# A change to a kernel

A Trainium2 kernel in Tile for eight cores. Each change is traced through the code before it is run; then its result is given, and at the end why.

## The reference

~~~python
import numpy as np
import jax
import jax.numpy as jnp
def _softmax(x, axis=-1):
    return jax.nn.softmax(x, axis=axis)
def _gelu(x):
    return jax.nn.gelu(x, approximate=True)
def _silu(x):
    return jax.nn.silu(x)
def _sigmoid(x):
    return jax.nn.sigmoid(x)
def _layernorm(x, axis=-1, eps=1e-05):
    m = jnp.mean(x, axis=axis, keepdims=True)
    v = jnp.var(x, axis=axis, keepdims=True)
    return (x - m) / jnp.sqrt(v + eps)
def _scatter_add(tgt, idx, src, axis=0):
    return tgt.at[idx].add(src)
def _segment_sum(src, seg, n):
    return jax.ops.segment_sum(src, seg, n)
kernel_name = 'mk_xattn_seq_d1_seqx_r4_71cd49'
def setup_float32(seed: int=0):
    np.random.seed(seed)
    _w = jnp.asarray
    def _rec_inputs():
        import jax
        import jax.numpy as jnp
        _rk = jax.random.key(0)
        x = -0.000125 + 0.9999 * jax.random.normal(jax.random.fold_in(_rk, 1), (16, 112, 512), jnp.float32)
        _lenS = 112 - jax.random.randint(jax.random.fold_in(_rk, 7), (16,), 0, max(1, 112 // 4) + 1, jnp.int32)
        _lenS2 = 375 - jax.random.randint(jax.random.fold_in(_rk, 8), (16,), 0, max(1, 375 // 4) + 1, jnp.int32)
        _ctx_1024P = jax.random.normal(jax.random.fold_in(_rk, 11), (16, 16, 256), jnp.float32)
        _ctx_1024c = jax.random.dirichlet(jax.random.fold_in(_rk, 511), 0.3 * jnp.ones((16,), jnp.float32), (16, 375))
        _ctx_1024t = jnp.einsum('bsk,bkd->bsd', _ctx_1024c, _ctx_1024P)
        _ctx_1024t = _ctx_1024t * jax.lax.rsqrt(jnp.mean(jnp.square(_ctx_1024t)) + 1e-12) * 0.953939
        ctx_1024 = 4.13588e-05 + 0.999923 * (_ctx_1024t + 0.3 * jax.random.normal(jax.random.fold_in(_rk, 611), (16, 375, 256), jnp.float32))
        return (x, ctx_1024)
    x, ctx_1024 = _rec_inputs()
    def _L0_xattn_setup():
        import jax, jax.numpy as jnp
        import numpy as np
        EPS = 1e-06
        def _rmsnorm(x, w):
            var = jnp.mean(jnp.square(x), axis=-1, keepdims=True)
            return x * jax.lax.rsqrt(var + EPS) * w
        key = jax.random.key(0)
        ks = jax.random.split(key, 6)
        B, N, M = (4, 1024, 512)
        d_model, memory_dim = (512, 256)
        hidden_states = jax.random.normal(ks[0], (B, N, d_model), dtype=jnp.float32)
        memory = jax.random.normal(ks[1], (B, M, memory_dim), dtype=jnp.float32)
        W_mem = jax.random.normal(ks[2], (d_model, memory_dim), dtype=jnp.float32) / np.sqrt(memory_dim)
        W_gate = jax.random.normal(ks[3], (d_model, 2 * d_model), dtype=jnp.float32) / np.sqrt(2 * d_model)
        b_gate = jax.random.normal(ks[4], (d_model,), dtype=jnp.float32) * 0.01
        norm_w = jnp.ones((d_model,), dtype=jnp.float32)
        return {'hidden_states': hidden_states, 'memory': memory, 'W_mem': W_mem, 'W_gate': W_gate, 'b_gate': b_gate, 'norm_w': norm_w}
    _L0_xattn_all = _L0_xattn_setup()
    _L0_xattn_in = {k: v for k, v in _L0_xattn_all.items() if k in ('W_mem', 'W_gate', 'b_gate', 'norm_w')}
    del _L0_xattn_all
    return {'x': x, 'ctx_1024': ctx_1024, 'L0_xattn_W_mem': _L0_xattn_in['W_mem'], 'L0_xattn_W_gate': _L0_xattn_in['W_gate'], 'L0_xattn_b_gate': _L0_xattn_in['b_gate'], 'L0_xattn_norm_w': _L0_xattn_in['norm_w']}
def reference_float32(x, ctx_1024, L0_xattn_W_mem, L0_xattn_W_gate, L0_xattn_b_gate, L0_xattn_norm_w):
    import jax
    import jax.numpy as jnp
    def _L0_xattn_ref(hidden_states, memory, W_mem, W_gate, b_gate, norm_w):
        import jax, jax.numpy as jnp
        import numpy as np
        EPS = 1e-06
        def _rmsnorm(x, w):
            var = jnp.mean(jnp.square(x), axis=-1, keepdims=True)
            return x * jax.lax.rsqrt(var + EPS) * w
        D = hidden_states.shape[-1]
        memory_proj = jnp.einsum('bme,de->bmd', memory, W_mem)
        scores = jnp.einsum('bnd,bmd->bnm', hidden_states, memory_proj) / jnp.sqrt(jnp.float32(D))
        attn = jax.nn.softmax(scores, axis=-1)
        memory_context = jnp.einsum('bnm,bmd->bnd', attn, memory_proj)
        gate_input = jnp.concatenate([hidden_states, memory_context], axis=-1)
        gate = jax.nn.sigmoid(jnp.einsum('bnf,df->bnd', gate_input, W_gate) + b_gate)
        fused = hidden_states + gate * memory_context
        return _rmsnorm(fused, norm_w)
    x = _L0_xattn_ref(x, ctx_1024, L0_xattn_W_mem, L0_xattn_W_gate, L0_xattn_b_gate, L0_xattn_norm_w)
    return x
_drawn_inputs = setup_float32
def setup_float32(seed=0):
    import zlib
    import numpy as np
    out = dict(_drawn_inputs(seed))
    spreads = {'L0_xattn_norm_w': (1.0, 0.2)}
    factors = {'L0_xattn_b_gate': 50.776}
    for name, (base, spread) in spreads.items():
        noise = np.random.default_rng([zlib.crc32(name.encode()), seed]).standard_normal(out[name].shape)
        drawn = base * np.exp(spread * noise) if base else spread * noise
        out[name] = jnp.asarray(drawn.astype(out[name].dtype))
    for name, factor in factors.items():
        out[name] = (out[name] * factor).astype(out[name].dtype)
    return out
def setup_inputs():
    return {k: jnp.asarray(v).astype(jnp.bfloat16) for k, v in setup_float32(0).items()}
def reference(**inputs):
    out = reference_float32(**{k: v.astype(jnp.float32) for k, v in inputs.items()})
    return jax.tree.map(lambda v: v.astype(jnp.bfloat16), out)
~~~

## The kernel

This version passes the check below.

~~~python
from concourse import mybir
from concourse.libnrt import (
    CoreAddress,
    get_dma_mask_from_physical,
    logical_to_physical_core_id,
)
AF = mybir.ActivationFunctionType
ALU = mybir.AluOpType
AX = mybir.AxisListType
BF = mybir.dt.bfloat16
F32 = mybir.dt.float32
I32 = mybir.dt.int32
SP = mybir.EngineType.SP
POOL = mybir.EngineType.Pool
PE = mybir.EngineType.PE
ACT = mybir.EngineType.Activation
DVE = mybir.EngineType.DVE
NB = 2
N = 112
D = 512
E = 256
M = 375
MP = 125
MT = 3
EPS = 1e-6
FS = D // 8
def input_shard_spec():
    axes = ("core_a", "core_b", "hbm")
    return {
        "x": (axes, None, None),
        "ctx_1024": (axes, None, None),
        "L0_xattn_W_gate": (axes, None),
    }
def kernel(tc, ins, outs):
    nc = tc.nc
    x, mem = ins["x"], ins["ctx_1024"]
    w, wg = ins["L0_xattn_W_mem"], ins["L0_xattn_W_gate"]
    bg, nw = ins["L0_xattn_b_gate"], ins["L0_xattn_norm_w"]
    out = outs[0]
    groups = [list(range(8))]
    with tc.sbuf_pool(name="sb", bufs=1) as sb, tc.psum_pool(name="ps", bufs=1) as ps:
        xn = [sb.tile([N, D], BF, name=f"xn{b}") for b in range(NB)]
        wn = [sb.tile([128, 2, E], BF, name=f"wn{i}") for i in range(2)]
        mn = [sb.tile([MP, MT, E], BF, name=f"mn{b}") for b in range(NB)]
        wgs = sb.tile([FS, 2 * D], BF, name="wgs")
        bgb = sb.tile([N, D], BF, name="bgb")
        nwb = sb.tile([N, D], BF, name="nwb")
        ident = sb.tile([128, 128], BF, name="ident")
        zer = sb.tile([128, D], BF, name="zer")
        epst = sb.tile([128, 1], F32, name="epst")
        mhalf = sb.tile([N, 1], F32, name="mhalf")
        junk = sb.tile([128, 1], F32, name="junk")
        nc.vector.memset(zer[:], 0.0)
        mv = mem.rearrange("b (p t) e -> p b t e", t=MT)
        wv = w.rearrange("(k p) e -> p k e", p=128)
        nc.sync.dma_start(out=xn[0][:], in_=x[0])
        nc.sync.dma_start(out=mn[0][:], in_=mv[:, 0])
        nc.sync.dma_start(out=wn[0][:], in_=wv[:, 0:2])
        nc.sync.dma_start(out=wn[1][:], in_=wv[:, 2:4])
        nc.sync.dma_start(out=wgs[:], in_=wg[:, :])
        nc.sync.dma_start(
            out=bgb[:], in_=bg.rearrange("(o f) -> o f", o=1).broadcast_to([N, D])
        )
        nc.sync.dma_start(out=xn[1][:], in_=x[1])
        nc.sync.dma_start(out=mn[1][:], in_=mv[:, 1])
        nc.sync.dma_start(
            out=nwb[:], in_=nw.rearrange("(o f) -> o f", o=1).broadcast_to([N, D])
        )
        nc.gpsimd.memset(ident[:], 1.0)
        nc.gpsimd.affine_select(
            out=ident[:], in_=ident[:], pattern=[[-1, 128]],
            compare_op=ALU.is_equal, fill=0.0, base=0, channel_multiplier=1,
        )
        nc.vector.memset(epst[:], EPS)
        nc.gpsimd.memset(mhalf[:], -0.5)
        recv = sb.tile([N, 7, NB, D], BF, name="recv")
        mine = [sb.tile([N, D], BF, name=f"mine{b}") for b in range(NB)]
        xT = [sb.tile([128, 4, N], BF, name=f"xT{b}") for b in range(NB)]
        qT = [sb.tile([128, 2, N], BF, name=f"qT{b}") for b in range(NB)]
        mT = [sb.tile([128, 2, M], BF, name=f"mT{b}") for b in range(NB)]
        wT = sb.tile([128, 2, D], BF, name="wT")
        w2T = sb.tile([128, 4, FS], BF, name="w2T")
        part1 = [sb.tile([128, 2, FS], BF, name=f"part1{i}") for i in range(2)]
        partg = sb.tile([128, 2, FS], BF, name="partg")
        full1 = [sb.tile([128, 8, 2, FS], BF, name=f"full1{i}") for i in range(2)]
        fullg = sb.tile([128, 8, 2, FS], BF, name="fullg")
        PT = [sb.tile([MP, MT, N], BF, name=f"PT{b}") for b in range(NB)]
        PTl = sb.tile([MP, N], BF, name="PTl")
        cT = [sb.tile([128, 2, N], BF, name=f"cT{b}") for b in range(NB)]
        def tp():
            return ps.tile([128, 1024], BF, name="tp", tag="tp", bufs=3)
        def mm(shape, name):
            return ps.tile(shape, F32, name=name, tag="mm", bufs=2)
        H = D // 2
        halves = (slice(0, H), slice(H, D))
        g0 = [ps.tile([N, D], F32, name=f"gt0{h}") for h in range(2)]
        g1 = ps.tile([N, D], F32, name="gt1")
        gt = (
            ((halves[0], g0[0][:, 0:H]), (halves[1], g0[1][:, 0:H])),
            ((halves[0], g1[:, 0:H]), (halves[1], g0[0][:, 0:H])),
        )
        def warm(b, n=D):
            nc.tensor.matmul(
                (g0[0], g1, g0[1])[b][:, 0:n], lhsT=zer[:, 0:N], rhs=zer[:, 0:n], start=True, stop=False,
                skip_group_check=True,
            )
        def x_tr(b):
            pt = tp()
            for k in range(4):
                nc.tensor.transpose(
                    pt[:, k * N : (k + 1) * N], xn[b][:, k * 128 : (k + 1) * 128],
                    ident[0:N, 0:N],
                )
            src = pt[:, 0 : 4 * N].rearrange("p (k n) -> p k n", k=4)
            if b == 0:
                for ks in (slice(0, 2), slice(2, 4)):
                    nc.vector.tensor_copy(out=xT[b][:, ks], in_=src[:, ks])
            else:
                nc.vector.tensor_copy(out=xT[b][:], in_=src)
        def q_mm(b):
            qp = (
                mm([128, 2, N], "qp") if b == 0
                else ps.tile([128, 2, N], F32, name="qq", tag="tp", bufs=3)
            )
            for i in range(2):
                for et in range(2):
                    for j in range(2):
                        k = 2 * i + j
                        nc.tensor.matmul(
                            qp[:, et, :], lhsT=wn[i][:, j, et * 128 : (et + 1) * 128],
                            rhs=xT[b][:, k], start=(k == 0 and et == 0),
                            stop=(k == 3 and et == 1), skip_group_check=True,
                        )
            if b == 0:
                nc.vector.tensor_scalar_mul(qT[b][:], qp[:], float(D) ** -0.5)
            else:
                nc.scalar.mul(qT[b][:], qp[:], float(D) ** -0.5)
        def m_tr(b):
            for ets in ((0,), (1,)) if b == 0 else ((0, 1),):
                pt = tp()
                for et in ets:
                    for t in range(MT):
                        nc.tensor.transpose(
                            pt[:, et * 384 + t * 128 : et * 384 + t * 128 + MP],
                            mn[b][:, t, et * 128 : (et + 1) * 128], ident[0:MP, 0:MP],
                        )
                lo, hi = ets[0], ets[-1] + 1
                dst = mT[b][:, lo:hi].rearrange("p e (t m) -> p e t m", t=MT)
                src = pt[:, 0:768].rearrange("p (e t m) -> p e t m", e=2, t=MT)
                yield lambda: nc.vector.tensor_copy(
                    out=dst, in_=src[:, lo:hi, :, 0:MP]
                )
        def w_tr(et):
            pt = tp()
            for k in range(4):
                nc.tensor.transpose(
                    pt[:, k * 128 : (k + 1) * 128],
                    wn[k // 2][:, k % 2, et * 128 : (et + 1) * 128], ident[:],
                )
            return lambda: nc.scalar.mul(wT[:, et, :], pt[:, 0:D], 0.5)
        def wg_tr():
            pt = tp()
            for c in range(8):
                nc.tensor.transpose(
                    pt[:, c * FS : (c + 1) * FS], wgs[:, c * 128 : (c + 1) * 128],
                    ident[0:FS, 0:FS],
                )
            src = pt[:, 0 : 8 * FS].rearrange("p (c f) -> p c f", c=8)
            for i in range(2):
                nc.scalar.copy(part1[i][:], src[:, 2 * i : 2 * i + 2])
            nc.scalar.copy(w2T[:], src[:, 4:8])
        def g_mm():
            gp = mm([128, 2, FS], "gp")
            for et in range(2):
                for k in range(4):
                    nc.tensor.matmul(
                        gp[:, et, :], lhsT=wn[k // 2][:, k % 2, et * 128 : (et + 1) * 128],
                        rhs=w2T[:, k, :], start=(k == 0), stop=(k == 3),
                    )
            nc.scalar.copy(partg[:], gp[:])
        sps, dgs, Ps = {}, {}, {}
        def s_mm(b):
            sps[b] = mm([N, M], "sp")
            for et in range(2):
                nc.tensor.matmul(
                    sps[b][:], lhsT=qT[b][:, et, :], rhs=mT[b][:, et, :],
                    start=(et == 0), stop=(et == 1),
                )
        nmx = [sb.tile([N, 1], F32, name=f"nmx{b}") for b in range(NB)]
        rs = [sb.tile([N, 1], F32, name=f"rs{b}") for b in range(NB)]
        ssum = [sb.tile([N, 1], F32, name=f"ssum{b}") for b in range(NB)]
        def smax(b):
            nc.vector.reduce_max(nmx[b][:], sps[b][:], axis=AX.X, negate=True)
        def sexp(b):
            Ps[b] = sb.tile([N, M], BF, name=f"P{b}")
            nc.scalar.activation(
                Ps[b][:], sps[b][:], AF.Exp, bias=nmx[b][:], scale=1.0,
                accum_out=ssum[b][:],
            )
        def sdiag(b):
            nc.vector.reciprocal(rs[b][:], ssum[b][:])
            dgs[b] = sb.tile([N, N], BF, name=f"dg{b}")
            nc.vector.tensor_scalar_mul(dgs[b][:], ident[0:N, 0:N], rs[b][:])
        def pt_of(b, t):
            return PTl[:] if (b, t) == (0, 2) else PT[b][:, t, :]
        def p_tr(b):
            pp = mm([MP, MT, N], "pp")
            last = ps.tile([MP, N], F32, name="pl", tag="tp", bufs=3) if b == 0 else None
            for t in range(MT):
                nc.tensor.matmul(
                    last[:] if (b, t) == (0, 2) else pp[:, t, :],
                    lhsT=Ps[b][:, t * MP : (t + 1) * MP], rhs=dgs[b][:],
                    start=True, stop=True,
                )
            if b == 0:
                nc.vector.tensor_copy(out=PT[b][:, 0:2], in_=pp[:, 0:2])
                nc.scalar.copy(PTl[:], last[:])
            else:
                nc.scalar.copy(PT[b][:], pp[:])
        def c_mm(b):
            for et in range(2):
                cp = (
                    mm([128, N], "cp") if et == 0
                    else ps.tile([128, N], F32, name="cq", tag="tp", bufs=3)
                )
                for t in range(MT):
                    nc.tensor.matmul(
                        cp[:], lhsT=mn[b][:, t, et * 128 : (et + 1) * 128],
                        rhs=pt_of(b, t), start=(t == 0), stop=(t == MT - 1),
                    )
                nc.scalar.copy(cT[b][:, et, :], cp[:])
        def bias(b, i=0):
            c, g = gt[b][i]
            if b != i:
                nc.vector.tensor_copy(out=g, in_=bgb[:, c])
            else:
                nc.scalar.copy(g, bgb[:, c])
        def gx_mm(b, ks=range(4), sel=(0, 1)):
            for k in ks:
                for c, g in (gt[b][i] for i in sel):
                    nc.tensor.matmul(
                        g, lhsT=xT[b][:, k, :],
                        rhs=full1[k // 2][:, c.start // FS : c.stop // FS, k % 2, :],
                        start=False, stop=False, skip_group_check=True,
                    )
        cxs = ([], [])
        def gate_mm(b, i):
            c, g = gt[b][i]
            for et in range(2):
                nc.tensor.matmul(
                    g, lhsT=cT[b][:, et, :],
                    rhs=fullg[:, c.start // FS : c.stop // FS, et, :],
                    start=False, stop=(et == 1), skip_group_check=True,
                )
        def cx_mm(b, i):
            cx = ps.tile([N, D], F32, name=f"cx{b}", tag="tp", bufs=3)[:, 0:H]
            cxs[b].append(cx)
            for et in range(2):
                nc.tensor.matmul(
                    cx, lhsT=cT[b][:, et, :], rhs=wT[:, et, halves[i]],
                    start=(et == 0), stop=(et == 1),
                )
        th = [sb.tile([N, D], BF, name=f"th{b}") for b in range(NB)]
        gc = [sb.tile([N, D], BF, name=f"gc{b}") for b in range(NB)]
        fu = [sb.tile([N, D], BF, name=f"fu{b}") for b in range(NB)]
        fw = [sb.tile([N, D], BF, name=f"fw{b}") for b in range(NB)]
        sq = [sb.tile([N, D], BF, name=f"sq{b}") for b in range(NB)]
        def tanh(b, i):
            nc.scalar.activation(th[b][:, halves[i]], gt[b][i][1], AF.Tanh, scale=0.5)
        def mix(b, i):
            h = halves[i]
            nc.vector.scalar_tensor_tensor(
                gc[b][:, h], th[b][:, h], 1.0, cxs[b][i], op0=ALU.add, op1=ALU.mult
            )
        def addx(b, i):
            h = halves[i]
            nc.vector.tensor_add(fu[b][:, h], gc[b][:, h], xn[b][:, h])
        ms = sb.tile([N, 1], F32, name="ms")
        rr0 = sb.tile([N, 1], F32, name="rr0")
        def norm_pool():
            nc.vector.tensor_tensor_reduce(
                sq[0][:], fu[0][:], fu[0][:], 1.0 / D, EPS, ALU.mult, ALU.add, ms[:],
            )
            nc.gpsimd.tensor_tensor(rr0[:], ms[:], mhalf[:], op=ALU.pow)
            nc.vector.tensor_mul(fw[0][:], fu[0][:], nwb[:])
        def last0():
            nc.vector.tensor_scalar_mul(mine[0][:], fw[0][:], rr0[:])
        def norm_act(b):
            ss = [sb.tile([N, 1], F32, name=f"ss{b}{i}") for i in range(2)]
            nc.scalar.activation(
                sq[b][:, halves[0]], fu[b][:, halves[0]], AF.Square,
                scale=float(D) ** -0.5, accum_out=ss[0][:],
            )
            nc.vector.tensor_tensor_reduce(
                sq[b][:, halves[1]], fu[b][:, halves[1]], fu[b][:, halves[1]],
                1.0 / D, EPS, ALU.mult, ALU.add, ss[1][:],
            )
            nc.vector.tensor_mul(fw[b][:], fu[b][:], nwb[:])
            rr = sb.tile([N, 1], F32, name=f"rr{b}")
            nc.scalar.activation(
                rr[:], ss[1][:], AF.Abs_reciprocal_sqrt, scale=1.0, bias=ss[0][:]
            )
            nc.vector.tensor_scalar_mul(mine[b][:], fw[b][:], rr[:])
        with tc.manual_schedule(engines={PE, ACT, DVE}):
            nc.scalar.activation(junk[:], epst[:], AF.Exp)
            for i in range(4):
                warm(i % 3)
            x_tr(0)
            warm(0, 256)
            for ev in m_tr(0):
                ev()
            q_mm(0)
            bias(0, 0)
            bias(0, 1)
            wg_tr()
            s_mm(0)
            smax(0)
            w_tr(0)()
            x_tr(1)
            (ev_m1,) = m_tr(1)
            sexp(0)
            ev_m1()
            g_mm()
            pieces = ((full1[0], part1[0]), (full1[1], part1[1]), (fullg, partg))
            with tc.collective(
                replica_groups=groups, shared_outs=[p[0][:] for p in pieces], sems=3
            ) as cg:
                for i, (dst, src) in enumerate(pieces):
                    cg.remote_dma_broadcast_einops(
                        dst[:].rearrange("p r c f -> p r (c f)"),
                        src[:].rearrange("p c f -> p (c f)"),
                        remote_sem=cg.sems[i], repeat="R p f -> S p R f",
                    )
                for i, (dst, src) in enumerate(pieces):
                    cg.wait_inc(cg.sems[i], 16, acquire=[dst[:]])
            q_mm(1)
            gx_mm(0, (0,))
            sdiag(0)
            ev_w1 = w_tr(1)
            p_tr(0)
            ev_w1()
            s_mm(1)
            smax(1)
            gx_mm(0, (1,))
            c_mm(0)
            bias(1, 0)
            sexp(1)
            gx_mm(0, (2, 3))
            gate_mm(0, 0)
            cx_mm(0, 0)
            gate_mm(0, 1)
            cx_mm(0, 1)
            tanh(0, 0)
            tanh(0, 1)
            sdiag(1)
            bias(1, 1)
            p_tr(1)
            gx_mm(1, sel=(0,))
            gx_mm(1, (0,), sel=(1,))
            c_mm(1)
            gx_mm(1, (1, 2, 3), sel=(1,))
            for i in range(2):
                gate_mm(1, i)
                cx_mm(1, i)
            for i in range(2):
                mix(0, i)
            for i in range(2):
                addx(0, i)
            for i in range(2):
                tanh(1, i)
            nc.scalar.activation(junk[:], epst[:], AF.Abs_reciprocal_sqrt)
            norm_pool()
            last0()
            for i in range(2):
                mix(1, i)
            for i in range(2):
                addx(1, i)
            norm_act(1)
        parts = (
            (range(1, 2), range(2, 5, 2), range(5, 7), range(3, 4), range(7, 8)),
            (range(1, 2), range(2, 5, 2), range(5, 7), range(3, 4), range(7, 8)),
        )
        base = (0, len(parts[0]))
        with tc.collective(
            replica_groups=groups, shared_outs=[recv[:]], sems=sum(map(len, parts))
        ) as cc:
            ov = out.rearrange("(r b) n d -> n r b d", b=NB)
            for arm in tc.SwitchCoreId([POOL, SP], n=128):
                rank = arm.logical % 8
                root = arm.logical - rank
                rp = logical_to_physical_core_id(root)
                addr = CoreAddress.from_physical(rp)
                def mask_of(r):
                    return get_dma_mask_from_physical(
                        logical_to_physical_core_id(root + r), rp
                    )
                if rank == 0:
                    cc.wait_entry_barrier(synchronizes=[recv[:]])
                    nc.sync.dma_start(out=ov[:, 0, 0], in_=mine[0][:])
                    for b in range(NB):
                        for g, part in enumerate(parts[b]):
                            rows = slice(part.start, part.stop, part.step)
                            slots = slice(part.start - 1, part.stop - 1, part.step)
                            if b == 0 and 7 in part:
                                nc.sync.dma_start(out=ov[:, 0, 1], in_=mine[1][:])
                            inc = sum(mask_of(r).bit_count() for r in part)
                            cc.wait_inc(
                                cc.sems[base[b] + g], inc,
                                acquire=[recv[:, slots, b, :]],
                            )
                            nc.sync.dma_start(
                                out=ov[:, rows, b], in_=recv[:, slots, b, :]
                            )
                else:
                    for b in range(NB):
                        g = [rank in part for part in parts[b]].index(True)
                        cc.remote_dma(
                            recv[:, rank - 1, b, :], mine[b][:],
                            remote_sem=cc.sems[base[b] + g],
                            pid=addr.pnc, routing_id=addr.rid,
                            dma_engine_mask=mask_of(rank),
                        )
~~~

## The check

Each version is built for the chip and then run in the instruction-level simulator with its race detector on. The run must end, and the outputs must be finite and agree with the reference within bounds. A version can fail by a data race, a semaphore race, a deadlock, NaN or inf, wrong values, a read of memory that it has not written, or a refusal by the build. The simulator fills memory that was never written with NaN and refuses most reads of bytes that still belong to an earlier tile. Tile gives a tile its slot at its first write; tiles of one tag take their slots in the order in which the code first writes them, while other ready work may be reordered; a deadlock over slots is found when the kernel is built.

## Change 1, to the kernel above

~~~diff
--- before.py
+++ after.py
@@ -63,9 +63,9 @@
         )
         nc.sync.dma_start(out=xn[1][:], in_=x[1])
         nc.sync.dma_start(out=mn[1][:], in_=mv[:, 1])
-        nc.sync.dma_start(
-            out=nwb[:], in_=nw.rearrange("(o f) -> o f", o=1).broadcast_to([N, D])
-        )
+        nwv = nw.rearrange("(o f) -> o f", o=1).broadcast_to([N, D])
+        for lo, hi in ((0, 40), (40, 80), (80, N)):
+            nc.sync.dma_start(out=nwb[lo:hi], in_=nwv[lo:hi])
         nc.gpsimd.memset(ident[:], 1.0)
         nc.gpsimd.affine_select(
             out=ident[:], in_=ident[:], pattern=[[-1, 128]],
@@ -97,7 +97,7 @@
         g1 = ps.tile([N, D], F32, name="gt1")
         gt = (
             ((halves[0], g0[0][:, 0:H]), (halves[1], g0[1][:, 0:H])),
-            ((halves[0], g1[:, 0:H]), (halves[1], g0[0][:, 0:H])),
+            ((halves[0], g1[:, 0:H]), (halves[1], g0[0][:, H:D])),
         )
         def warm(b, n=D):
             nc.tensor.matmul(
@@ -231,10 +231,12 @@
                 nc.scalar.copy(cT[b][:, et, :], cp[:])
         def bias(b, i=0):
             c, g = gt[b][i]
-            if b != i:
+            if b == i == 0:
+                nc.vector.tensor_copy(out=g0[0][:], in_=bgb[:])
+            elif b == 0:
+                nc.scalar.copy(g, bgb[:, c])
+            else:
                 nc.vector.tensor_copy(out=g, in_=bgb[:, c])
-            else:
-                nc.scalar.copy(g, bgb[:, c])
         def gx_mm(b, ks=range(4), sel=(0, 1)):
             for k in ks:
                 for c, g in (gt[b][i] for i in sel):
@@ -276,11 +278,20 @@
             h = halves[i]
             nc.vector.tensor_add(fu[b][:, h], gc[b][:, h], xn[b][:, h])
         ms = sb.tile([N, 1], F32, name="ms")
+        junkw = sb.tile([N, H], BF, name="junkw")
         rr0 = sb.tile([N, 1], F32, name="rr0")
+        ss00 = sb.tile([N, 1], F32, name="ss00")
+        def square0():
+            nc.scalar.activation(
+                junkw[:], fu[0][:, 0:H], AF.Square,
+                scale=float(D) ** -0.5, accum_out=ss00[:],
+            )
         def norm_pool():
             nc.vector.tensor_tensor_reduce(
-                sq[0][:], fu[0][:], fu[0][:], 1.0 / D, EPS, ALU.mult, ALU.add, ms[:],
-            )
+                sq[0][:, halves[1]], fu[0][:, halves[1]], fu[0][:, halves[1]],
+                1.0 / D, EPS, ALU.mult, ALU.add, ms[:],
+            )
+            nc.gpsimd.tensor_tensor(ms[:], ms[:], ss00[:], op=ALU.add)
             nc.gpsimd.tensor_tensor(rr0[:], ms[:], mhalf[:], op=ALU.pow)
             nc.vector.tensor_mul(fw[0][:], fu[0][:], nwb[:])
         def last0():
@@ -306,7 +317,7 @@
             for i in range(4):
                 warm(i % 3)
             x_tr(0)
-            warm(0, 256)
+            warm(2, 256)
             for ev in m_tr(0):
                 ev()
             q_mm(0)
@@ -347,25 +358,26 @@
             sexp(1)
             gx_mm(0, (2, 3))
             gate_mm(0, 0)
+            gate_mm(0, 1)
             cx_mm(0, 0)
-            gate_mm(0, 1)
             cx_mm(0, 1)
             tanh(0, 0)
             tanh(0, 1)
             sdiag(1)
-            bias(1, 1)
             p_tr(1)
+            mix(0, 0)
+            mix(0, 1)
+            addx(0, 0)
+            square0()
+            addx(0, 1)
             gx_mm(1, sel=(0,))
             gx_mm(1, (0,), sel=(1,))
             c_mm(1)
             gx_mm(1, (1, 2, 3), sel=(1,))
             for i in range(2):
                 gate_mm(1, i)
+            for i in range(2):
                 cx_mm(1, i)
-            for i in range(2):
-                mix(0, i)
-            for i in range(2):
-                addx(0, i)
             for i in range(2):
                 tanh(1, i)
             nc.scalar.activation(junk[:], epst[:], AF.Abs_reciprocal_sqrt)
~~~

### Trace

1. The hunks, in order.
- `nwb` load: one DMA becomes three, for partitions 0:40, 40:80 and 80:112, on the SP queue.
- `gt[1][1]`: its accumulator moves from `g0[0][:, 0:H]` to `g0[0][:, H:D]`, same PSUM bank, columns 256:512.
- `bias`: (0,0) becomes a Vector copy of all 512 columns into `g0[0]`; (0,1) moves to Scalar; (1,0) stays on Vector.
- New SBUF tiles `junkw` [112,256] bf16 and `ss00` [112,1] fp32; new `square0`; `norm_pool` reduces half 1 only and adds `ss00` on GpSimd.
- `warm(0, 256)` becomes `warm(2, 256)`, on the bank of `g0[1]`.
- Schedule: `gate_mm(0, 1)` goes before `cx_mm(0, 0)`; `bias(1, 1)` is removed; `mix(0,*)`, `addx(0,*)` and `square0` come before batch 1's gate; `cx_mm(1,*)` goes after both `gate_mm(1,*)`.

2. `nwb`. The ranges (0,40), (40,80), (80,112) cover 112 rows with no gap or overlap. Both sides have the same row count, and the source is a step-0 row broadcast, which a DMA source may be. By the Trainium skill's DMA page the slowest dims 40, 40 and 32 give 10, 10 and 16 engines; the sequencer fills each count up to 16, so each DMA still signals fully. The readers are `tensor_mul(fw[b][:], fu[b][:], nwb[:])`; they touch all three regions, so Tile makes them depend on three writes. Input loads go from 9 to 11, and their semaphores are Tile's to assign. Closed.

3. has_written bits of `g0[0]`. Do columns 256:512 have set bits when batch 1 accumulates there with `start=False`? The loop `warm(i % 3)` for i = 0..3 hits `g0[0]`, `g1`, `g0[1]`, `g0[0]`, each with n=512 and `start=True`. The last write to `g0[0]` therefore sets the bits of all 512 columns, over four quadrants since 112 rounds up to 128. The old `warm(0, 256)` would have cleared the bank and set only 0:256, so batch 1's first matmul at 256:512 would have overwritten the bias. The new code sends that short warm to index 2, which is `g0[1]`. No later `start=True` targets `g0[0]`: `gx_mm` and `gate_mm` both pass `start=False`. The PSUM page of the Trainium skill says Vector and Scalar writes leave the bits alone, so the bias seed is added to. Closed by the pair of hunks together.

4. `g0[1]` after `warm(2, 256)`: bits are cleared over the bank and set on columns 0:256. Its only user is `gt[0][1]` at `g0[1][:, 0:H]`, exactly 0:256. `bias(0, 1)` then seeds it and `gx_mm(0)` adds. `g1` keeps its full warm, and `gt[1][0]` uses 0:256. Closed.

5. Bias without `bias(1, 1)`. Who writes `g0[0][:, H:D]`? `bias(0, 0)`: `b == i == 0` holds, so `nc.vector.tensor_copy(out=g0[0][:], in_=bgb[:])` writes columns 256:512 from `bgb[:, 256:512]`. `gt[1][1]` pairs `halves[1]` with `g0[0][:, H:D]`, so the bias columns match. Batch 0's matmuls on `g0[0]` stay in 0:256, so the second half still holds bare bias when `gx_mm(1, (0,), sel=(1,))` adds k=0. Then `(1, 2, 3)` follow, then `gate_mm(1, 1)` with et=0,1: each k once. `bias(1, 0)` falls to `else`, Vector into `g1`. The writes are fp32, the word size PSUM requires. Closed.

6. Bank conflict. `tanh(0, 0)` on Scalar reads columns 0:256 of `g0[0]` while PE may want columns 256:512 of the same bank. Can they overlap? The Trainium skill says disjoint columns of one bank and quadrant still collide. Both accesses are to one tile, and Tile serializes same-bank accesses of two engines within a tensor. `tanh(0, 0)` is traced before `gx_mm(1, (0,), sel=(1,))`, so PE waits for it. `tanh(1, 1)` is traced after `gate_mm(1, 1)` and nothing writes that bank later. No unordered pair.

7. Does that wait form a cycle? PE at `gx_mm(1, sel=(1,))` needs `tanh(0, 0)`. Scalar's work before it is the `cT[0]` copies, `sexp(1)` and earlier work; `tanh(0, 0)` needs `gate_mm(0, 0)`, earlier on PE. No cycle.

8. Slots of tag `tp`, three of them. The late sequence of first writes is `cq`(0), cx(0,0), cx(0,1), `cq`(1), cx(1,0), cx(1,1).
- `cq`(1) takes the slot of `cq`(0), freed by the Scalar copy into `cT[0]`.
- cx(1,0) and cx(1,1) need slots freed by the `cT[1]` copy or by `mix(0, *)`.
- Vector's order is `sdiag(1)`, `mix(0,0)`, `mix(0,1)`, `addx(0,0)`, `addx(0,1)`. `mix(0,*)` needs `tanh(0,*)` and cx(0,*), all issued earlier.
- Scalar's order is `tanh(0,*)`, the `PT[1]` copy, `square0`, the `cT[1]` copies, `tanh(1,*)`. `square0` waits for `addx(0, 0)`, which needs no `cT[1]`. The `PT[1]` copy needs `p_tr(1)`, which needs `sdiag(1)`, which needs `sexp(1)`, earlier on Scalar.

No wait points back. The first-write order of tag `mm` is unchanged: qp, sp, gp, pp, sp, cp, pp, cp.

9. Indices of `cxs`. `cx_mm(0,0)` and `cx_mm(0,1)` append in order before `mix(0,*)` is traced; `cx_mm(1,0)` and `cx_mm(1,1)` append in order before `mix(1,*)`. `cT[0]` and `fullg` are written before the reordered `gate_mm(0, 1)`. Closed.

10. Norm of batch 0. `square0` accumulates (fu·512^-0.5)² over columns 0:256, giving sum0/512 in `ss00`. `norm_pool` reduces columns 256:512 with scale 1/512 and seed EPS, giving sum1/512 + EPS in `ms`. GpSimd adds them and takes pow -0.5 against `mhalf`. The total is mean square + EPS, with EPS counted once. `norm_act` uses the same split. `square0` is traced after `addx(0, 0)`, which writes `fu[0][:, 0:H]`, and `norm_pool` after `addx(0, 1)`. `sq[0][:, 0:H]` is now unwritten, and no line reads it.

11. GpSimd legality and order. `ms`, `ss00`, `mhalf` and `rr0` are SBUF fp32 [112,1] tiles starting at partition 0. The add in place and the pow are a Pool read-after-write; each core reads only its own 16 partitions, and Tile tracks the dependency on `ms`. The add depends on Scalar's `ss00` and Vector's `ms`; `last0` depends on `rr0`. Could Pool's freedom of order hurt? It is not in `manual_schedule`, but the data dependencies still bind it.

12. `square0` sits between Tanh calls. A table switch costs time only, since the load is placed before any activation that needs it. `junkw` is output only, 512 bytes per partition.

13. Forecast. The riskiest new access is batch 1's accumulation into `g0[0][:, H:D]`. Its bits are kept by `warm(2, 256)`, its seed comes from the full `tensor_copy(out=g0[0][:], in_=bgb[:])`, and its bank conflict with `tanh(0, 0)` is ordered by Tile's same-bank tracking. No fault was found in slots, waits or arithmetic. A pass is expected; the remaining doubt is in the builder's handling of the same-bank overlap.

Verdict before the run: it passes the check (chance of passing: 90 in 100).

### Result

The version passed the check.

## Why change 1 passed

A near version gave wrong values:

~~~text
AssertionError: relative error 2.582217e-02 > 2e-2
assert 0.025822167480889287 < 0.02
~~~

From that version to this one:

~~~diff
--- before.py
+++ after.py
@@ -318,5 +318,5 @@
                 warm(i % 3)
             x_tr(0)
-            warm(0, 256)
+            warm(2, 256)
             for ev in m_tr(0):
                 ev()
~~~

The risky point is batch 1's second gate accumulator, moved to `g0[0][:, H:D]`, columns 256:512 of a bank that batch 0 also uses. Its bias is an engine write, the Vector copy `nc.vector.tensor_copy(out=g0[0][:], in_=bgb[:])`, and its matmuls all pass `start=False`. The Trainium skill's PSUM page decides: a first-flag matmul clears the written-bits of the whole bank over its quadrants, engine writes leave bits alone, and a later matmul adds where the bit is set and overwrites where it is clear.

Here the last `start=True` write to `g0[0]` is the fourth of the `warm(i % 3)` calls, 512 columns wide, so both halves add onto the bias. `warm(2, 256)` puts the short warm on `g0[1]`, where only columns 0:256 are used.

The near version keeps `warm(0, 256)`. That clears the bank's bits and sets only 0:256 again. The k=0 matmul of batch 1 then overwrites the bias in 256:512, so half the columns of one of each core's two batches, a quarter of the output, lose `b_gate`. The values stay finite, hence 2.582217e-02 against 2e-2. In the kernel before the change the same call was harmless because both users of `g0[0]` stayed in `[:, 0:H]`.

The trace in hindsight. The forecast was right. Step 3 decided it: it worked out that a short warm on `g0[0]` would make batch 1's first matmul overwrite the bias, which is the near version's failure, and named `warm(2, 256)` as the line that prevents it. Steps 4 and 5 closed the other bank and the full-width seed. The doubt left in step 13, the same-bank overlap of `tanh(0, 0)` with batch 1's matmuls, is settled for the simulator by the clean run; on a chip it was not run, and rests on Tile's same-bank ordering within one tensor.

To carry over. When an accumulator seeded by a Vector or Scalar write moves to other columns of a PSUM bank, find the last `start=True` matmul on that bank and check that it, or a matmul between it and the seed, wrote every column that later `start=False` matmuls must add to, and that no 1- or 2-byte transpose into that bank has cleared the bits since.
